# A change to a kernel

A Trainium2 kernel in raw Bass. Each change is traced through the code before it is run; then its result is given, and at the end why.

## The inputs

From the reference program:

~~~python
kernel_name = 'mk_conv_seq_d1_conv_nchw256_r4_f70084'
_drawn_inputs = setup_inputs
def setup_inputs(seed: int=0):
    np.random.seed(seed)
    _w = jnp.asarray
    def _rec_inputs():
        import jax
        import jax.numpy as jnp
        _gk = jax.random.key(seed)
        x = -0.0002091 + 1 * jax.random.normal(jax.random.fold_in(_gk, 1), (32, 64, 56, 56), jnp.float32)
        return x
    x = _rec_inputs()
    def _L0_conv_setup():
        import jax, jax.numpy as jnp
        import numpy as np
        EPS = 1e-05
        def _conv3x3(x, w, stride=1):
            return jax.lax.conv_general_dilated(x, w, window_strides=(stride, stride), padding=((1, 1), (1, 1)), dimension_numbers=('NCHW', 'OIHW', 'NCHW'))
        def _bn(x, gamma, beta, mean, var):
            inv = gamma * jax.lax.rsqrt(var + EPS)
            return x * inv[None, :, None, None] + (beta - mean * inv)[None, :, None, None]
        key = jax.random.key(seed)
        ks = jax.random.split(key, 11)
        N, C, H, W = (32, 64, 56, 56)
        x = jax.random.normal(ks[0], (N, C, H, W), dtype=jnp.float32)
        fan = C * 9
        w1 = jax.random.normal(ks[1], (C, C, 3, 3), dtype=jnp.float32) / np.sqrt(fan)
        w2 = jax.random.normal(ks[2], (C, C, 3, 3), dtype=jnp.float32) / np.sqrt(fan)
        g1 = jax.random.uniform(ks[3], (C,), dtype=jnp.float32, minval=0.5, maxval=1.5)
        b1 = jax.random.normal(ks[4], (C,), dtype=jnp.float32) * 0.1
        m1 = jax.random.normal(ks[5], (C,), dtype=jnp.float32) * 0.1
        v1 = jax.random.uniform(ks[6], (C,), dtype=jnp.float32, minval=0.5, maxval=1.5)
        g2 = jax.random.uniform(ks[7], (C,), dtype=jnp.float32, minval=0.5, maxval=1.5)
        b2 = jax.random.normal(ks[8], (C,), dtype=jnp.float32) * 0.1
        m2 = jax.random.normal(ks[9], (C,), dtype=jnp.float32) * 0.1
        v2 = jax.random.uniform(ks[10], (C,), dtype=jnp.float32, minval=0.5, maxval=1.5)
        return {'x': x, 'w1': w1, 'g1': g1, 'b1': b1, 'm1': m1, 'v1': v1, 'w2': w2, 'g2': g2, 'b2': b2, 'm2': m2, 'v2': v2}
    _L0_conv_all = _L0_conv_setup()
    _L0_conv_in = {k: v for k, v in _L0_conv_all.items() if k in ('w1', 'g1', 'b1', 'm1', 'v1', 'w2', 'g2', 'b2', 'm2', 'v2')}
    del _L0_conv_all
    return {'x': x, 'L0_conv_w1': _L0_conv_in['w1'], 'L0_conv_g1': _L0_conv_in['g1'], 'L0_conv_b1': _L0_conv_in['b1'], 'L0_conv_m1': _L0_conv_in['m1'], 'L0_conv_v1': _L0_conv_in['v1'], 'L0_conv_w2': _L0_conv_in['w2'], 'L0_conv_g2': _L0_conv_in['g2'], 'L0_conv_b2': _L0_conv_in['b2'], 'L0_conv_m2': _L0_conv_in['m2'], 'L0_conv_v2': _L0_conv_in['v2']}
def setup_inputs(seed=0):
    import zlib
    import numpy as np
    out = dict(_drawn_inputs(seed))
    spreads = {}
    factors = {}
    for name, (base, spread) in spreads.items():
        noise = np.random.default_rng([zlib.crc32(name.encode()), seed]).standard_normal(out[name].shape)
        drawn = base * np.exp(spread * noise) if base else spread * noise
        out[name] = jnp.asarray(drawn.astype(out[name].dtype))
    for name, factor in factors.items():
        out[name] = (out[name] * factor).astype(out[name].dtype)
    return out
~~~

## The kernel

This version passes the check below. Lines that stand in the diff are not repeated here, as marked.

~~~python
from contextlib import ExitStack
import concourse.bass as bass
from concourse import mybir
F32 = mybir.dt.float32
F32R = mybir.dt.float32r
ALU = mybir.AluOpType
ACT = mybir.ActivationFunctionType
EPS = 1e-5
# ... lines 9 to 16 stand in the diff
    H, W = ROWS, COLUMNS
    P = 2 * C
    NQ = H // 2
    NP = NQ + 1
    WQ = W // 2
    assert P == 128 and N % 4 == 0 and N > 8
    HALF1 = ((0, (NP + 1) // 2), ((NP + 1) // 2, NP))
    HALF2 = ((0, NQ // 2), (NQ // 2, NQ))
    MAXN = HALF1[0][1] * WQ
    HPLANE = NP * (WQ + 1) + 1
    XPLANE = NQ * (WQ + 1) + 1
    RUN = NQ * (WQ + 1)
    with ExitStack() as ctx:
        def sb(name, shape, dt=F32):
            return ctx.enter_context(nc.sbuf_tensor(name, shape, dt))
        def sem(name):
            return ctx.enter_context(nc.semaphore(name))
        x_sb = sb("x_sb", [P, XBUFS, 2 * (XPLANE + 1)])
        x_outer = sb("x_outer", [P, 2, RUN])
        x_inner = sb("x_inner", [P, TBUFS, 2, RUN])
        x_hi = sb("x_hi", [P, 2, 4, NQ, WQ], F32R)
        x_lo = sb("x_lo", [P, 2, 4, NQ, WQ], F32R)
        hidden = sb("hidden", [P, 2 * (HPLANE + 1)])
        t_inner = sb("t_inner", [P, 2, NP, WQ])
        t_outer = sb("t_outer", [P, 2, NP, WQ])
        ti_hi = sb("ti_hi", [P, 2, NP, WQ], F32R)
        ti_lo = sb("ti_lo", [P, 2, NP, WQ], F32R)
        h_hi = sb("h_hi", [P, 2, 2, NP, WQ], F32R)
        h_lo = sb("h_lo", [P, 2, 2, NP, WQ], F32R)
# ... lines 46 to 62 stand in the diff
        psum = ctx.enter_context(nc.psum_tensor("psum", [P, 2, 4, 512], F32))
# ... lines 64 to 83 stand in the diff
        xhi_ready = {"inner": sem("xhi_inner"), "outer": sem("xhi_outer")}
        xlo_ready = {"inner": sem("xlo_inner"), "outer": sem("xlo_outer")}
        th_ready, hhi_ready, hlo_ready = (
            {which: sem(f"{what}_{which}") for which in ("t1", "t2", "outer")} for what in ("th", "hhi", "hlo"))
        inner = {1: sem("inner1"), 2: sem("inner2")}
        z_ready = {1: sem("z1_ready"), 2: sem("z2_ready")}
        res_ready = sem("res_ready")
        joined = {1: sem("joined1"), 2: sem("joined2")}
        outer = {1: sem("outer1"), 2: sem("outer2")}
        hidden_ready = sem("hidden_ready")
        out_ready = sem("out_ready")
        stored = [sem("stored_a"), sem("stored_b")]
        x_rows = x.rearrange("n p c r -> n (p c) r")
        out_rows = out.rearrange("n p c s (h r) -> n (p c) h s r", h=2)
        hid_data = hidden[:, 0:2 * (HPLANE + 1)].rearrange("p (s r) -> p s r", s=2)[:, :, 0:NP * (WQ + 1)] \
            .rearrange("p s (r c) -> p s r c", c=WQ + 1)
        hid_cols = hidden[:, 0:2 * HPLANE].rearrange("p (s r) -> p s r", s=2)[:, :, 0:NP * (WQ + 1)] \
            .rearrange("p s (r c) -> p s r c", c=WQ + 1)
        def wait(eng, semaphore, value):
            if isinstance(value, int) and value <= 0:
# ... lines 104 to 110 stand in the diff
                    step(turn * 4 + (2 + k), (2 + k) % 4)
            for s in range(N - 6, N + 2):
                step(s, s % 4)
        def is_step(s, number):
# ... lines 115 to 123 stand in the diff
                done[0] += 1
                ins.then_inc(semaphore, 1)
# ... lines 126 to 168 stand in the diff
            full, places = (x_outer[:], slice(0, 2)) if which == "outer" else (x_inner[:, k], slice(2, 4))
            return full.rearrange("p s (j c) -> p s j c", c=WQ + 1)[:, :, :, 0:WQ], places
        def x_part(t, k, places):
            return t[:, k % 2, places]
        def until(n, k):
            return (n - k % 2) * 8 + 16
        def hidden_rows(half):
            return slice(0, NP) if half is None else slice(*HALF1[half])
        def hidden_parts(which, b, half=None):
            rows = hidden_rows(half)
            if which != "outer":
# ... lines 180 to 185 stand in the diff
            eng.dma_start(x_sb[:, k % XBUFS, :], x_rows[n]).then_inc(x_in[k % XBUFS], 16)
        block = ctx.enter_context(nc.Block())
        @block.sync
        def _(sp):
            def store(n, half):
                wait(sp, out_ready, 2 * n + half + 1)
# ... lines 192 to 203 stand in the diff
                    wait(sp, tx_ready["outer"], s + 3 - XBUFS)
                    load(sp, s + 2, k + 2)
                if there_is(s, s - 2):
                    store(s - 2, 0)
                    store(s - 2, 1)
                if not isinstance(s, int) or 0 <= s < N - 3:
                    wait(sp, res_ready, 2 * s)
                    load_even(s + 3, (k + 3) % 4)
            run(sp, step)
            for half in range(2):
# ... lines 214 to 261 stand in the diff
                cells = runs(x_sb[:, k % XBUFS], 0, XPLANE + 1).rearrange("p s (j c) -> p s j c", c=WQ + 1)
# ... lines 263 to 275 stand in the diff
            def join(conv, n, half, before):
                r0, r1 = (HALF1, HALF2)[conv - 1][half]
                width = (r1 - r0) * WQ
                dve.wait_ge(z_ready[conv], 2 * n + half + 1)
                dve.wait_ge(inner[conv], 2 * (2 * n + half) + 2)
                wait(dve, *((hidden_ready if before[0] == 1 else out_ready), 2 * before[1] + half + 1))
                t1 = psum[:, half, SUM_T1, 0:width].unsqueeze(1).broadcast_to((P, 2, width))
                nc.vector.tensor_tensor(psum[:, half, EVEN:ODD + 1, 0:width], t1, z[:, half, :, 0:width],
                                        ALU.add).then_inc(joined[conv], 1)
# ... lines 285 to 296 stand in the diff
                rows = hidden_rows(half)
                wait(dve, hlo_ready["outer"], n)
                nc.vector.tensor_tensor(t_outer[:, :, rows], hid_cols[:, :, rows, 0:WQ],
# ... lines 300 to 306 stand in the diff
                ka, kl = (k + 1) % 4, (k + 3) % 4
                if is_step(s, N):
                    sum_hidden(N - 1, 0)
                    difference_hidden(N - 1, 0)
                    outer_hidden(N - 1, 0)
                    split_hidden("t1", N - 1, kl % 2, 0)
                    split_hidden("t2", N - 1, kl % 2, 0)
                    sum_hidden(N - 1, 1)
                    difference_hidden(N - 1, 1)
                    join(2, N - 2, 1, before_conv2(N - 2))
                    split_hidden("outer", N - 1, kl % 2, 0)
                    outer_hidden(N - 1, 1)
                    split_hidden("t1", N - 1, kl % 2, 1)
                    split_hidden("t2", N - 1, kl % 2, 1)
                    join(2, N - 1, 0, before_conv2(N - 1))
                    split_hidden("outer", N - 1, kl % 2, 1)
                    return
                if last:
                    sum_hidden(s - 1)
                if there_is(s, s - 2):
# ... lines 327 to 337 stand in the diff
                if now:
                    join(1, s, 1, (2, s - 2))
                if ahead:
# ... lines 341 to 377 stand in the diff
            def residual(n, k, half):
                j0, j1 = HALF2[half]
                width = (j1 - j0) * WQ
                before = before_conv2(n)
                act.wait_ge(joined[before[0]], 2 * before[1] + half + 1)
                for i, bank, share in ((0, SUM_T1, 0.5), (1, SUM_T2, -0.5)):
                    ins = nc.scalar.activation(psum[:, half, bank, 0:width].rearrange("p (j q) -> p j q", q=WQ),
                                               x_full("inner", k)[0][:, i, j0:j1], ACT.Copy, scale=share)
                ins.then_inc(res_ready, 1)
            def high_hidden(which, n, b, half=None):
                full, hi, _ = hidden_parts(which, b, half)
                act.wait_ge(th_ready[which], n + 1 + (half or 0))
                wait(act, *((inner[2], 4 * n) if which != "outer" else (outer[2], 2 * (n - 1))))
                nc.scalar.activation(hi, full, ACT.Copy).then_inc(hhi_ready[which], 1)
            def copy_sum(conv, n, half):
                r0, r1 = (HALF1, HALF2)[conv - 1][half]
# ... lines 394 to 404 stand in the diff
                wait(act, th_ready["outer"], n)
                src = psum[:, half, EVEN:ODD + 1, 0:(k1 - k0) * WQ].rearrange("p s (r q) -> p s r q", q=WQ)
                if half == 0:
                    relu(slice(0, C), 0, src[:, :, 0, :])
                    relu(slice(0, P), slice(1, k1), src[:, :, 1:, :]).then_inc(hidden_ready, 1)
                else:
                    end = k1 - k0 - 1
                    relu(slice(C, P), NP - 1, src[:, :, end, :])
                    relu(slice(0, P), slice(k0, NP - 1), src[:, :, 0:end, :]).then_inc(hidden_ready, 1)
            def relu_out(n, half):
                j0, j1 = HALF2[half]
                act.wait_ge(outer[2], 2 * n + half + 1)
                wait(act, stored[half], 16 * n)
                nc.scalar.activation(out_sb[:, half], psum[:, half, EVEN:ODD + 1, 0:(j1 - j0) * WQ],
                                     ACT.Relu).then_inc(out_ready, 1)
            def step(s, k):
                ahead, now, last = there_is(s, s + 1), there_is(s, s), there_is(s, s - 1)
                ka, kl = (k + 1) % 4, (k + 3) % 4
                if is_step(s, N):
                    residual(N - 1, kl, 0)
                    high_hidden("t1", N - 1, kl % 2, 0)
                    high_hidden("t2", N - 1, kl % 2, 0)
                    relu_hidden(N - 1, 1)
                    high_hidden("outer", N - 1, kl % 2, 0)
                    relu_out(N - 2, 0)
                    copy_sum(2, N - 1, 0)
                    high_hidden("t1", N - 1, kl % 2, 1)
                    high_hidden("t2", N - 1, kl % 2, 1)
                    residual(N - 1, kl, 1)
                    high_hidden("outer", N - 1, kl % 2, 1)
                    relu_out(N - 2, 1)
# ... lines 436 to 457 stand in the diff
                if there_is(s, s - 2):
                    relu_out(s - 2, 1)
                if last:
                    high_hidden("outer", s - 1, kl % 2)
# ... lines 462 to 472 stand in the diff
                    high_x("outer", s + 1, ka)
                if last:
                    copy_sum(2, s - 1, 1)
            run(act, step)
        @block.tensor
        def _(pe):
            def sum_products(conv, half, i, bank, passes, onto):
                r0, r1 = (HALF1, HALF2)[conv - 1][half]
                width = (r1 - r0) * WQ
                whole = 1 - half if conv == 1 else 0
                todo = [(far, t, w) for far in (whole, 1 - whole) for t, w in passes]
                for at, (far, t, w) in enumerate(todo):
                    j0, j1 = r0 + far, r1 + far
                    skipped = 0
# ... lines 487 to 499 stand in the diff
                    hi, lo = x_hi[:, b, place], x_lo[:, b, place]
                elif i in (1, 2):
                    hi, lo = ti_hi[:, i - 1], ti_lo[:, i - 1]
                else:
# ... lines 504 to 518 stand in the diff
                for bank in (EVEN, ODD):
                    nc.tensor.matmul(psum[:, half, bank, 0:MAXN], hidden[:, 0:P], hidden[:, 0:MAXN],
                                     start=True, stop=True).then_inc(bits_set, 1)
# ... lines 522 to 528 stand in the diff
                    for half in range(2):
# ... lines 530 to 538 stand in the diff
                    if store:
# ... lines 540 to 553 stand in the diff
    import numpy as np
    import concourse.bacc as bacc
    from concourse.bass_utils import run_bass_kernel_spmd
    given = {name: np.asarray(a) for name, a in inputs.items()}
    batch, channels, height, width = given["x"].shape
    planes = np.transpose(given["x"].reshape(batch, channels, height // 2, 2, width // 2, 2), (0, 3, 1, 5, 2, 4))
    even = np.pad(planes[:, :, :, 0], ((0, 0),) * 4 + ((0, 1),)).reshape(batch, 2, channels, -1)
# ... lines 561 to 573 stand in the diff
    out = nc.dram_tensor("out_dram", (batch, 2, channels, 2, height * width // 4), F32, kind="ExternalOutput").ap()
    residual_block(nc, dram["x"], dram["w1"], dram["w2"], dram["params"], out)
    result = run_bass_kernel_spmd(nc, [{f"{name}_dram": a for name, a in arrays.items()}], core_ids=[0])
    found = result.results[0]["out_dram"].reshape(batch, 2, channels, 2, height // 2, width // 2)
    return np.ascontiguousarray(np.transpose(found, (0, 2, 4, 1, 5, 3))).reshape(batch, channels, height, width)
~~~

## The check

Each version is built for the chip and then run in the instruction-level simulator with its race detector on. The run must end, and the outputs must be finite and agree with the reference within bounds. A version can fail by a data race, a semaphore race, a deadlock, NaN or inf, wrong values, a read of memory that it has not written, or a refusal by the build. The simulator fills memory that was never written with NaN and refuses most reads of bytes that still belong to an earlier tile.

## Change 1, to the kernel above

~~~diff
--- before.py
+++ after.py
@@ -9,8 +9,10 @@
 XBUFS = 2
 ROWS, COLUMNS = 56, 56
 TBUFS = 4
+X_BLOCKS = ((0, 0, 1, 0), (0, 1, 0, 0), (0, 1, 1, 1), (1, 0, 0, 1), (1, 0, 1, 2), (1, 1, 0, 2))
+HID_BLOCKS = ((0, 0, 0, 1), (0, 0, 1, 0), (0, 1, 0, 0), (1, 0, 1, 2), (1, 1, 0, 2), (1, 1, 1, 1))
 OUTER = {1: {3: 0, 0: 1}, 2: {3: 0, 0: 1}}
-WARM_UP = 5
+WARM_UP = 2
 EVEN, ODD, SUM_T1, SUM_T2 = range(4)
 def residual_block(nc, x, w1, w2, params, out):
     N, _, C, _ = x.shape
@@ -46,17 +48,16 @@
         z = sb("z", [P, 2, 2, MAXN])
         out_sb = sb("out_sb", [P, 2, 2, (NQ // 2) * WQ])
         spare = {1: z[:].rearrange("p h s r -> p (h s r)"), 2: out_sb[:].rearrange("p h s r -> p (h s r)")}
-        def scratch(conv, at, kinds):
-            size = kinds * 3 * C
-            return spare[conv][:, at:at + size].rearrange("p (k h c) -> p k h c", k=kinds, h=3)
-        w_raw = {conv: scratch(conv, 0, 3) for conv in (1, 2)}
-        bn = sb("bn", [P, 8 + 4 * C])
-        var = sb("var", [P, 2 + 2 * C])
-        inv = sb("inv", [P, 2 + 2 * C])
-        tmp = sb("tmp", [P, 2 + 2 * C])
+        w_raw = {conv: spare[conv][:, 0:6 * P].rearrange("p (k f c) -> p k f c", k=3, f=2) for conv in (1, 2)}
+        w_sum = {conv: spare[conv][:, 6 * P:8 * P].rearrange("p (f c) -> p f c", f=2) for conv in (1, 2)}
+        COLS = 2 + C
+        bn = sb("bn", [P, 2 * COLS + 4])
+        gamma = bn[:, COLS:2 * COLS]
+        var = sb("var", [P, COLS])
+        inv = sb("inv", [P, COLS])
+        tmp = sb("tmp", [P, COLS])
+        half_inv = sb("half_inv", [P, COLS])
         bias = sb("bias", [P, 2])
-        g_t = {conv: scratch(conv, 9 * C, 4) for conv in (1, 2)}
-        g_sum = {conv: scratch(conv, 21 * C, 1)[:, 0] for conv in (1, 2)}
         wmat = {1: sb("w1_mat", [P, 4, 2, P]), 2: sb("w2_mat", [P, 4, 2, P])}
         w_hi = {1: sb("w1_hi", [P, 4, 2, P], F32R), 2: sb("w2_hi", [P, 4, 2, P], F32R)}
         w_lo = {1: sb("w1_lo", [P, 4, 2, P], F32R), 2: sb("w2_lo", [P, 4, 2, P], F32R)}
@@ -64,20 +65,19 @@
         x_in = [sem(f"x_in{i}") for i in range(XBUFS)]
         w_in = {1: sem("w1_in"), 2: sem("w2_in")}
         bn_in = sem("bn_in")
-        mat_zeroed = sem("mat_zeroed")
         zeroed = sem("zeroed")
         bits_set = sem("bits_set")
+        bn_step = sem("bn_step")
         var_ready = sem("var_ready")
         std_ready = sem("std_ready")
         inv_ready = sem("inv_ready")
-        bn_step = {1: sem("bn_step1"), 2: sem("bn_step2")}
-        scale_ready = {1: sem("scale1_ready"), 2: sem("scale2_ready")}
         bias_ready = sem("bias_ready")
+        w2_scaled = sem("w2_scaled")
         prep = {1: sem("prep1"), 2: sem("prep2")}
         outer_taps = {1: sem("outer_taps1"), 2: sem("outer_taps2")}
-        sets = ("inner1", "outer1", "all2")
-        mat_filled, mat_ready, whi_ready, wlo_ready = (
-            {which: sem(f"{what}_{which}") for which in sets} for what in ("filled", "mat", "whi", "wlo"))
+        whi_ready = {1: sem("whi1"), 2: sem("whi2")}
+        wlo_ready = {1: sem("wlo1"), 2: sem("wlo2")}
+        first_sum = sem("first_sum")
         even_in = [sem(f"even_in{i}") for i in range(TBUFS)]
         summed = [sem(f"summed{i}") for i in range(TBUFS)]
         tx_ready = {"inner": sem("tx_inner"), "outer": sem("tx_outer")}
@@ -104,7 +104,7 @@
                 return
             eng.wait_ge(semaphore, value)
         def run(eng, step):
-            for s in (-1, 0, 1):
+            for s in (0, 1):
                 step(s, s % 4)
             with eng.Fori(0, (N - 8) // 4) as turn:
                 for k in range(4):
@@ -115,9 +115,6 @@
             return isinstance(s, int) and s == number
         def there_is(s, image):
             return not isinstance(s, int) or 0 <= image < N
-        X_BLOCKS = ((0, 0, 1, 0), (0, 1, 0, 0), (0, 1, 1, 1), (1, 0, 0, 1), (1, 0, 1, 2), (1, 1, 0, 2))
-        HID_BLOCKS = ((0, 0, 0, 1), (0, 0, 1, 0), (0, 1, 0, 0), (1, 0, 1, 2), (1, 1, 0, 2), (1, 1, 1, 1))
-        FILTERS = {"inner1": (1, slice(1, 3)), "outer1": (1, slice(0, 4, 3)), "all2": (2, slice(0, 4))}
         def chain(eng, semaphore):
             done = [0]
             def after(ins):
@@ -126,43 +123,24 @@
                 eng.wait_ge(semaphore, done[0])
             return after
         def double_inner_filters(eng, conv, after):
-            w, g, total = w_raw[conv], g_t[conv], g_sum[conv]
-            after(eng.tensor_tensor(total[:], w[:, :, 0, :], w[:, :, 2, :], ALU.add))
-            eng.tensor_tensor(g[:, 1], total[:], w[:, :, 1, :], ALU.add)
-            after(eng.tensor_tensor(g[:, 2], total[:], w[:, :, 1, :], ALU.subtract))
+            w, mat, total = w_raw[conv], wmat[conv], w_sum[conv]
+            after(eng.tensor_tensor(total, w[:, 0], w[:, 2], ALU.add))
+            eng.tensor_tensor(mat[:, 2], total, w[:, 1], ALU.subtract).then_inc(prep[conv], 1)
+            eng.tensor_tensor(mat[:, 1], total, w[:, 1], ALU.add).then_inc(prep[conv], 1)
         def double_outer_filters(conv):
-            nc.scalar.wait_ge(w_in[conv], 16)
-            nc.scalar.activation(g_t[conv][:, 0], w_raw[conv][:, :, 0, :], ACT.Copy, scale=2.0)
-            nc.scalar.activation(g_t[conv][:, 3], w_raw[conv][:, :, 2, :], ACT.Copy,
+            nc.scalar.activation(wmat[conv][:, 0], w_raw[conv][:, 0], ACT.Copy, scale=2.0)
+            nc.scalar.activation(wmat[conv][:, 3], w_raw[conv][:, 2], ACT.Copy,
                                  scale=-2.0).then_inc(outer_taps[conv], 1)
-        def fill_matrix(copy, which, blocks):
-            conv, filters = FILTERS[which]
-            for far, ki, mo, kh in blocks:
-                half = slice(ki * C, ki * C + C)
-                ins = copy(wmat[conv][half, filters, far, mo * C:mo * C + C], g_t[conv][half, filters, kh, :])
-            ins.then_inc(mat_filled[which], 1)
-        def scale_matrix(eng, which):
-            conv, filters = FILTERS[which]
-            eng.wait_ge(mat_filled[which], 1)
-            eng.wait_ge(scale_ready[conv], 1)
-            part = wmat[conv][:, filters].rearrange("p i f (s c) -> p i (f s) c", c=C)
-            row = inv[:, 2 + (conv - 1) * C:2 + conv * C]
-            scale = row.unsqueeze(1).unsqueeze(1).broadcast_to((P, part.shape[1], 4, C))
-            eng.tensor_tensor(part, part, scale, ALU.mult).then_inc(mat_ready[which], 1)
-        def high_weights(which):
-            conv, part = FILTERS[which]
-            nc.scalar.wait_ge(mat_ready[which], 1)
-            nc.scalar.activation(w_hi[conv][:, part], wmat[conv][:, part], ACT.Copy).then_inc(whi_ready[which], 1)
-        def low_weights(eng, which):
-            conv, part = FILTERS[which]
-            eng.wait_ge(whi_ready[which], 1)
-            eng.tensor_tensor(w_lo[conv][:, part], wmat[conv][:, part], w_hi[conv][:, part].bitcast(F32),
-                              ALU.subtract).then_inc(wlo_ready[which], 1)
-        def newton_step(eng, after, part):
-            after(eng.tensor_tensor(tmp[:, part], inv[:, part], inv[:, part], ALU.mult))
-            after(eng.tensor_tensor(tmp[:, part], tmp[:, part], var[:, part], ALU.mult))
-            after(eng.tensor_scalar(tmp[:, part], tmp[:, part], -0.5, 1.5, ALU.mult, ALU.add))
-            after(eng.tensor_tensor(inv[:, part], inv[:, part], tmp[:, part], ALU.mult))
+        def high_weights(conv):
+            nc.scalar.wait_ge(prep[conv], 3)
+            nc.scalar.wait_ge(outer_taps[conv], 1)
+            nc.scalar.activation(w_hi[conv][:], wmat[conv][:], ACT.Copy).then_inc(whi_ready[conv], 1)
+        def low_weights(eng, conv):
+            eng.wait_ge(whi_ready[conv], 1)
+            eng.tensor_tensor(w_lo[conv][:], wmat[conv][:], w_hi[conv][:].bitcast(F32),
+                              ALU.subtract).then_inc(wlo_ready[conv], 1)
+        def landed(n, k):
+            return (n - k) * (16 // TBUFS) + (16 if k else 0)
         def runs(cells, first, step):
             return cells[:, first:first + 2 * step].rearrange("p (s r) -> p s r", s=2)[:, :, 0:RUN]
         def x_full(which, k):
@@ -180,6 +158,8 @@
                 i = ("t1", "t2").index(which)
                 return t_inner[:, i, rows], ti_hi[:, i, rows], ti_lo[:, i, rows]
             return t_outer[:, :, rows], h_hi[:, b, :, rows], h_lo[:, b, :, rows]
+        def splits(which, n):
+            return n + 1 if which == "outer" else n
         def before_conv2(n):
             return (2, n - 1) if isinstance(n, int) and n == N - 1 else (1, n + 1)
         def load(eng, n, k):
@@ -192,12 +172,11 @@
                 sp.dma_start(out_rows[n][:, half], out_sb[:, half]).then_inc(stored[half], 16)
             def load_even(n, k):
                 sp.dma_start(x_inner[:, k, 0], x_rows[n][:, 0:RUN]).then_inc(even_in[k], 16)
+            load(sp, 0, 0)
             sp.dma_start(bn[:], params).then_inc(bn_in, 16)
-            load(sp, 0, 0)
-            load_even(0, 0)
+            load_even(1, 1)
+            load(sp, 1, 1)
             sp.dma_start(w_raw[2], w2).then_inc(w_in[2], 16)
-            load(sp, 1, 1)
-            load_even(1, 1)
             load_even(2, 2)
             def step(s, k):
                 if not isinstance(s, int) or 0 <= s < N - 2:
@@ -214,48 +193,56 @@
                 sp.wait_ge(stored[half], 16 * N)
         @block.gpsimd
         def _(pool):
-            nc.gpsimd.memset(wmat[1][:], 0.0).then_inc(mat_zeroed, 1)
             nc.gpsimd.memset(hidden[:], 0.0).then_inc(zeroed, 1)
-            nc.gpsimd.memset(wmat[2][:], 0.0).then_inc(mat_zeroed, 1)
             def add_odd(n, k):
-                pool.wait_ge(even_in[k], (n - k) * (16 // TBUFS) + 16)
+                pool.wait_ge(even_in[k], landed(n, k))
                 odd = x_rows[n][:, XPLANE + 1:XPLANE + 1 + RUN]
                 pool.dma_start(x_inner[:, k, 0], odd, accum_op=ALU.add).then_inc(summed[k], 16)
-            add_odd(0, 0)
-            after, row = chain(pool, bn_step[2]), slice(2 + C, 2 + 2 * C)
-            pool.wait_ge(inv_ready, 2)
-            newton_step(pool, after, row)
-            after(pool.tensor_tensor(inv[:, row], inv[:, row], bn[:, 8 + C:8 + 2 * C], ALU.mult))
-            pool.tensor_scalar(inv[:, row], inv[:, row], 0.5, None, ALU.mult).then_inc(scale_ready[2], 1)
-            scale_matrix(pool, "inner1")
-            scale_matrix(pool, "outer1")
-            after = chain(pool, prep[2])
+            after = chain(pool, bn_step)
+            pool.wait_ge(std_ready, 1)
+            pool.wait_ge(inv_ready, 1)
+            after(pool.tensor_tensor(tmp[:], inv[:], inv[:], ALU.mult))
+            after(pool.tensor_tensor(tmp[:], tmp[:], var[:], ALU.mult))
+            after(pool.tensor_scalar(tmp[:], tmp[:], -0.5, 1.5, ALU.mult, ALU.add))
+            after(pool.tensor_tensor(inv[:], inv[:], tmp[:], ALU.mult))
+            after(pool.tensor_tensor(inv[:], inv[:], gamma, ALU.mult))
+            pool.tensor_scalar(half_inv[:], inv[:], 0.5, None, ALU.mult)
+            after(pool.tensor_tensor(bias[:], bn[:, 2 * COLS + 2:], inv[:, 0:2], ALU.mult))
+            pool.tensor_tensor(bias[:], bn[:, 2 * COLS:2 * COLS + 2], bias[:], ALU.subtract).then_inc(bias_ready, 1)
+            add_odd(1, 1)
             pool.wait_ge(w_in[2], 16)
-            double_inner_filters(pool, 2, after)
-            scale_matrix(pool, "all2")
+            pool.wait_ge(bn_step, 6)
+            part = w_raw[2].rearrange("p k f (s c) -> p (k f) s c", c=C)
+            scale = half_inv[:, 2:].unsqueeze(1).unsqueeze(1).broadcast_to((P, 6, 2, C))
+            pool.tensor_tensor(part, part, scale, ALU.mult).then_inc(w2_scaled, 1)
+            pool.wait_ge(w2_scaled, 1)
+            double_inner_filters(pool, 2, chain(pool, prep[2]))
             def step(s, k):
-                if is_step(s, 0):
-                    low_weights(pool, "all2")
                 if there_is(s, s + 2):
                     add_odd(s + 2, (k + 2) % 4)
             run(pool, step)
         @block.vector
         def _(dve):
+            dve.wait_ge(bn_in, 16)
+            nc.vector.tensor_scalar(var[:], bn[:, 0:COLS], EPS, None, ALU.add).then_inc(var_ready, 1)
             dve.wait_ge(w_in[1], 16)
             double_inner_filters(dve, 1, chain(dve, prep[1]))
-            dve.wait_ge(mat_zeroed, 1)
-            fill_matrix(nc.vector.tensor_copy, "inner1", X_BLOCKS)
-            after, part, row = chain(dve, bn_step[1]), slice(0, 2 + C), slice(2, 2 + C)
+            def first_x():
+                dve.wait_ge(x_in[0], 16)
+                cells = runs(x_sb[:, 0], 0, XPLANE + 1).rearrange("p s (j c) -> p s j c", c=WQ + 1)
+                planes = x_full("inner", 0)[0]
+                nc.vector.tensor_tensor(planes[:, 1], cells[:, 1, :, 0:WQ], cells[:, 0, :, 0:WQ],
+                                        ALU.subtract).then_inc(tx_ready["inner"], 1)
+                nc.vector.tensor_tensor(planes[:, 0], cells[:, 0, :, 0:WQ], cells[:, 1, :, 0:WQ],
+                                        ALU.add).then_inc(first_sum, 1)
+                cells = x_sb[:, 0, 0:2 * XPLANE].rearrange("p (s r) -> p s r", s=2)[:, :, 0:RUN] \
+                    .rearrange("p s (j c) -> p s j c", c=WQ + 1)
+                nc.vector.tensor_tensor(t_outer[:, :, 0:NQ], cells[:, :, :, 0:WQ], cells[:, :, :, 1:WQ + 1],
+                                        ALU.subtract).then_inc(tx_ready["outer"], 1)
             dve.wait_ge(std_ready, 1)
-            nc.vector.reciprocal(inv[:, part], inv[:, part]).then_inc(inv_ready, 1)
-            nc.vector.reciprocal(inv[:, 2 + C:], inv[:, 2 + C:]).then_inc(inv_ready, 1)
-            dve.wait_ge(inv_ready, 1)
-            newton_step(dve, after, part)
-            nc.vector.tensor_tensor(inv[:, 0:2], inv[:, 0:2], bn[:, 0:2], ALU.mult)
-            after(nc.vector.tensor_tensor(inv[:, row], inv[:, row], bn[:, 8:8 + C], ALU.mult))
-            nc.vector.tensor_scalar(inv[:, row], inv[:, row], 0.5, None, ALU.mult).then_inc(scale_ready[1], 1)
-            after(nc.vector.tensor_tensor(bias[:], bn[:, 6:8], inv[:, 0:2], ALU.mult))
-            nc.vector.tensor_tensor(bias[:], bn[:, 4:6], bias[:], ALU.subtract).then_inc(bias_ready, 1)
+            nc.vector.reciprocal(inv[:], inv[:]).then_inc(inv_ready, 1)
+            first_x()
+            low_weights(dve, 1)
             def difference_x(n, k):
                 dve.wait_ge(x_in[k % XBUFS], until(n, k))
                 wait(dve, res_ready, 2 * (n - TBUFS) + 2)
@@ -263,13 +250,13 @@
                 nc.vector.tensor_tensor(x_full("inner", k)[0][:, 1], cells[:, 1, :, 0:WQ], cells[:, 0, :, 0:WQ],
                                         ALU.subtract).then_inc(tx_ready["inner"], 1)
             def outer_x(n, k):
-                wait(dve, xlo_ready["outer"], n)
+                wait(dve, xlo_ready["outer"], n - 1)
                 cells = x_sb[:, k % XBUFS]
                 nc.vector.tensor_tensor(x_outer[:], runs(cells, 0, XPLANE), runs(cells, 1, XPLANE),
                                         ALU.subtract).then_inc(tx_ready["outer"], 1)
             def split_x(which, n, k):
                 full, places = x_full(which, k)
-                dve.wait_ge(xhi_ready[which], n + 1)
+                dve.wait_ge(xhi_ready[which], n)
                 nc.vector.tensor_tensor(x_part(x_lo, k, places), full,
                                         x_part(x_hi, k, places).bitcast(F32),
                                         ALU.subtract).then_inc(xlo_ready[which], 1)
@@ -285,12 +272,14 @@
             def sum_hidden(n, half=None):
                 rows = hidden_rows(half)
                 dve.wait_ge(hidden_ready, 2 * n + (2 if half is None else half + 1))
-                wait(dve, hlo_ready["t1"], n)
+                if is_step(n, 1):
+                    dve.wait_ge(inner[2], 4)
+                wait(dve, hlo_ready["t1"], n - 1)
                 nc.vector.tensor_tensor(t_inner[:, 0, rows], hid_data[:, 0, rows, 0:WQ], hid_data[:, 1, rows, 0:WQ],
                                         ALU.add).then_inc(th_ready["t1"], 1)
             def difference_hidden(n, half=None):
                 rows = hidden_rows(half)
-                wait(dve, hlo_ready["t2"], n)
+                wait(dve, hlo_ready["t2"], n - 1)
                 nc.vector.tensor_tensor(t_inner[:, 1, rows], hid_data[:, 1, rows, 0:WQ], hid_data[:, 0, rows, 0:WQ],
                                         ALU.subtract).then_inc(th_ready["t2"], 1)
             def outer_hidden(n, half=None):
@@ -300,7 +289,7 @@
                                         hid_cols[:, :, rows, 1:WQ + 1], ALU.subtract).then_inc(th_ready["outer"], 1)
             def split_hidden(which, n, b, half=None):
                 full, hi, lo = hidden_parts(which, b, half)
-                dve.wait_ge(hhi_ready[which], n + 1 + (half or 0))
+                dve.wait_ge(hhi_ready[which], splits(which, n) + (half or 0))
                 nc.vector.tensor_tensor(lo, full, hi.bitcast(F32), ALU.subtract).then_inc(hlo_ready[which], 1)
             def step(s, k):
                 ahead, now, last = there_is(s, s + 1), there_is(s, s), there_is(s, s - 1)
@@ -327,11 +316,13 @@
                     join(2, s - 2, 1, before_conv2(s - 2))
                 if last:
                     difference_hidden(s - 1)
+                if last and not is_step(s, 1):
                     split_hidden("t1", s - 1, kl % 2)
                 if now:
                     join(1, s, 0, (2, s - 2))
-                if last:
+                if last and not is_step(s, 1):
                     split_hidden("t2", s - 1, kl % 2)
+                if last:
                     outer_hidden(s - 1)
                 if ahead:
                     difference_x(s + 1, ka)
@@ -341,37 +332,27 @@
                     outer_x(s + 1, ka)
                 if last:
                     split_hidden("outer", s - 1, kl % 2)
-                if is_step(s, -1):
-                    low_weights(dve, "inner1")
                 if ahead:
                     split_x("inner", s + 1, ka)
                 if last:
                     join(2, s - 1, 0, before_conv2(s - 1))
-                if is_step(s, -1):
-                    low_weights(dve, "outer1")
+                if is_step(s, 1):
+                    low_weights(dve, 2)
                 if ahead:
                     split_x("outer", s + 1, ka)
             run(dve, step)
         @block.scalar
         def _(act):
             act.dma_start(w_raw[1], w1).then_inc(w_in[1], 16)
-            act.wait_ge(bn_in, 16)
-            nc.scalar.activation(var[:, 0:2], bn[:, 2:4], ACT.Copy, bias=EPS)
-            nc.scalar.activation(var[:, 2:], bn[:, 8 + 2 * C:], ACT.Copy, bias=EPS).then_inc(var_ready, 1)
             act.wait_ge(var_ready, 1)
             nc.scalar.activation(inv[:], var[:], ACT.Sqrt).then_inc(std_ready, 1)
-            def copy(to, taps):
-                return nc.scalar.activation(to, taps, ACT.Copy)
+            act.wait_ge(w_in[1], 16)
             double_outer_filters(1)
-            act.wait_ge(outer_taps[1], 1)
-            act.wait_ge(mat_zeroed, 1)
-            fill_matrix(copy, "outer1", X_BLOCKS)
-            double_outer_filters(2)
-            high_weights("inner1")
+            high_weights(1)
             def high_x(which, n, k):
                 full, places = x_full(which, k)
                 if which == "inner":
-                    act.wait_ge(summed[k], (n - k) * (16 // TBUFS) + 16)
+                    act.wait_ge(summed[k], landed(n, k))
                 act.wait_ge(tx_ready[which], n + 1)
                 wait(act, outer[1], 2 * (n - 1))
                 nc.scalar.activation(x_part(x_hi, k, places), full, ACT.Copy).then_inc(xhi_ready[which], 1)
@@ -394,11 +375,17 @@
                 width = (r1 - r0) * WQ
                 act.wait_ge(inner[conv], 2 * (2 * n + half) + 1)
                 t2 = psum[:, half, SUM_T2, 0:width]
-                nc.scalar.activation(z[:, half, 0, 0:width], t2, ACT.Identity, bias=bias[:, conv - 1:conv])
-                nc.scalar.activation(z[:, half, 1, 0:width], t2, ACT.Identity, bias=bias[:, conv - 1:conv],
-                                     scale=-1.0).then_inc(z_ready[conv], 1)
+                if conv == 1:
+                    nc.scalar.activation(z[:, half, 0, 0:width], t2, ACT.Copy)
+                    ins = nc.scalar.activation(z[:, half, 1, 0:width], t2, ACT.Copy, scale=-1.0)
+                else:
+                    nc.scalar.activation(z[:, half, 0, 0:width], t2, ACT.Identity, bias=bias[:, 1:2])
+                    ins = nc.scalar.activation(z[:, half, 1, 0:width], t2, ACT.Identity, bias=bias[:, 1:2],
+                                               scale=-1.0)
+                ins.then_inc(z_ready[conv], 1)
             def relu(rows, pairs, sums):
-                return nc.scalar.activation(hid_data[rows, :, pairs, 0:WQ], sums[rows], ACT.Relu)
+                return nc.scalar.activation(hid_data[rows, :, pairs, 0:WQ], sums[rows], ACT.Relu,
+                                            bias=bias[rows, 0:1], scale=half_inv[rows, 0:1])
             def relu_hidden(n, half):
                 k0, k1 = HALF1[half]
                 act.wait_ge(outer[1], 2 * n + half + 1)
@@ -436,22 +423,19 @@
                     copy_sum(2, N - 1, 1)
                     return
                 if is_step(s, 0):
-                    act.wait_ge(prep[2], 2)
-                    act.wait_ge(outer_taps[2], 1)
-                    act.wait_ge(mat_zeroed, 2)
-                    fill_matrix(copy, "all2", HID_BLOCKS)
                     act.wait_ge(bias_ready, 1)
                     act.wait_ge(zeroed, 1)
                 if last:
                     relu_hidden(s - 1, 1)
                 if now:
                     copy_sum(1, s, 0)
-                if last:
+                if last and not is_step(s, 1):
                     high_hidden("t1", s - 1, kl % 2)
                 if there_is(s, s - 2):
                     relu_out(s - 2, 0)
-                if last:
+                if last and not is_step(s, 1):
                     high_hidden("t2", s - 1, kl % 2)
+                if last:
                     residual(s - 1, kl, 0)
                 if now:
                     copy_sum(1, s, 1)
@@ -462,11 +446,11 @@
                     copy_sum(2, s - 1, 0)
                     residual(s - 1, kl, 1)
                 if is_step(s, 0):
-                    high_weights("all2")
+                    act.wait_ge(w2_scaled, 1)
+                    double_outer_filters(2)
+                    high_weights(2)
                 if ahead:
                     high_x("inner", s + 1, ka)
-                if is_step(s, -1):
-                    high_weights("outer1")
                 if now:
                     relu_hidden(s, 0)
                 if ahead:
@@ -487,13 +471,18 @@
                     if conv == 1:
                         skipped = max(1 - j0, 0)
                         j0, j1 = max(j0, 1) - 1, min(j1, NQ + 1) - 1
-                    moving = t[:, j0:j1, :].rearrange("p r q -> p (r q)")
                     first = skipped * WQ
-                    ins = nc.tensor.matmul(psum[:, half, bank, first:first + (j1 - j0) * WQ],
-                                           w[:, i, far, :], moving,
+                    sums = psum[:, half, bank, first:first + (j1 - j0) * WQ].rearrange("p (r q) -> p r q", q=WQ)
+                    ins = nc.tensor.matmul(sums, w[:, i, far, :], t[:, j0:j1, 0:WQ],
                                            start=not onto and at == 0, stop=at == len(todo) - 1,
                                            skip_group_check=onto)
                 return ins
+            def whole_passes(conv, i):
+                if conv == 2:
+                    return ((t_inner[:, i - 1], wmat[2]),)
+                if i in (1, 2):
+                    return ((x_inner[:, 0, i - 1].rearrange("p (j c) -> p j c", c=WQ + 1), wmat[1]),)
+                return ((t_outer[:, OUTER[1][i]], wmat[1]),)
             def passes_of(conv, i, b):
                 if conv == 1:
                     place = (OUTER[1] | {1: 2, 2: 3})[i]
@@ -504,15 +493,23 @@
                     hi, lo = h_hi[:, b, OUTER[2][i]], h_lo[:, b, OUTER[2][i]]
                 return (hi, w_hi[conv]), (hi, w_lo[conv]), (lo, w_hi[conv])
             def inner_products_2(n, half, more=0):
-                pe.wait_ge(hlo_ready["t1"], n + 1 + more)
-                pe.wait_ge(hlo_ready["t2"], n + 1 + more)
+                first = is_step(n, 0)
+                if first:
+                    pe.wait_ge(th_ready["t1"], 1)
+                    pe.wait_ge(th_ready["t2"], 1)
+                else:
+                    pe.wait_ge(hlo_ready["t1"], n + more)
+                    pe.wait_ge(hlo_ready["t2"], n + more)
                 pe.wait_ge(res_ready, 2 * n + half + 1)
-                sum_products(2, half, 2, SUM_T2, passes_of(2, 2, 0), True).then_inc(inner[2], 1)
-                sum_products(2, half, 1, SUM_T1, passes_of(2, 1, 0), True).then_inc(inner[2], 1)
+                sum_products(2, half, 2, SUM_T2, whole_passes(2, 2) if first else passes_of(2, 2, 0),
+                             True).then_inc(inner[2], 1)
+                sum_products(2, half, 1, SUM_T1, whole_passes(2, 1) if first else passes_of(2, 1, 0),
+                             True).then_inc(inner[2], 1)
             def outer_products(conv, n, b, half):
                 pe.wait_ge(joined[conv], 2 * n + half + 1)
                 for i, bank in ((0, EVEN), (3, ODD)):
-                    ins = sum_products(conv, half, i, bank, passes_of(conv, i, b), True)
+                    passes = whole_passes(1, i) if conv == 1 and is_step(n, 0) else passes_of(conv, i, b)
+                    ins = sum_products(conv, half, i, bank, passes, True)
                 ins.then_inc(outer[conv], 1)
             pe.wait_ge(zeroed, 1)
             for half in range(2):
@@ -522,7 +519,6 @@
             for _ in range(WARM_UP):
                 nc.tensor.matmul(psum[:, 1, ODD, 0:MAXN], hidden[:, 0:P], hidden[:, 0:MAXN],
                                  start=True, stop=True).then_inc(bits_set, 1)
-            pe.wait_ge(wlo_ready["inner1"], 1)
             def step(s, k):
                 now, last, store = there_is(s, s), there_is(s, s - 1), there_is(s, s - 2)
                 if is_step(s, N):
@@ -530,9 +526,24 @@
                         outer_products(2, N - 2, k % 2, half)
                         inner_products_2(N - 1, half, half)
                     return
+                if is_step(s, 0):
+                    pe.wait_ge(prep[1], 2)
+                    pe.wait_ge(tx_ready["inner"], 1)
+                    for half in range(2):
+                        sum_products(1, half, 2, SUM_T2, whole_passes(1, 2), False).then_inc(inner[1], 1)
+                        if half == 0:
+                            pe.wait_ge(prep[1], 3)
+                            pe.wait_ge(first_sum, 1)
+                        sum_products(1, half, 1, SUM_T1, whole_passes(1, 1), False).then_inc(inner[1], 1)
+                    pe.wait_ge(outer_taps[1], 1)
+                    pe.wait_ge(tx_ready["outer"], 1)
+                    for half in range(2):
+                        outer_products(1, 0, 0, half)
+                    pe.wait_ge(wlo_ready[1], 1)
+                    return
                 for half in range(2):
                     if now:
-                        pe.wait_ge(xlo_ready["inner"], s + 1)
+                        pe.wait_ge(xlo_ready["inner"], s)
                         wait(pe, joined[2], 2 * (s - 2) + half + 1)
                         for i, bank in ((2, SUM_T2), (1, SUM_T1)):
                             sum_products(1, half, i, bank, passes_of(1, i, k % 2), False).then_inc(inner[1], 1)
@@ -540,14 +551,14 @@
                         pe.wait_ge(hlo_ready["outer"], s if is_step(s, N + 1) else s - 1)
                         outer_products(2, s - 2, k % 2, half)
                 if is_step(s, 1):
-                    pe.wait_ge(wlo_ready["all2"], 1)
+                    pe.wait_ge(prep[2], 3)
+                if is_step(s, 2):
+                    pe.wait_ge(wlo_ready[2], 1)
                 for half in range(2):
                     if last:
                         inner_products_2(s - 1, half)
-                    if is_step(s, 0):
-                        pe.wait_ge(wlo_ready["outer1"], 1)
                     if now:
-                        pe.wait_ge(xlo_ready["outer"], s + 1)
+                        pe.wait_ge(xlo_ready["outer"], s)
                         outer_products(1, s, k % 2, half)
             run(pe, step)
 def kernel(**inputs):
@@ -561,13 +572,19 @@
     odd = np.pad(planes[:, :, :, 1], ((0, 0),) * 4 + ((1, 0),)).reshape(batch, 2, channels, -1)
     between = ((0, 0),) * 3
     arrays = {"x": np.concatenate([np.pad(even, between + ((0, 1),)), np.pad(odd, between + ((0, 3),))], axis=3)}
-    for layer in (1, 2):
+    for layer, blocks in ((1, X_BLOCKS), (2, HID_BLOCKS)):
         w = np.transpose(given[f"L0_conv_w{layer}"], (1, 2, 3, 0))
-        arrays[f"w{layer}"] = np.ascontiguousarray(np.concatenate([w, w]))
-    columns = np.stack([given[f"L0_conv_{name}{layer}"] for name in "gvbm" for layer in (1, 2)], axis=1)
-    columns = np.concatenate([columns, columns])
-    row = np.concatenate([given[f"L0_conv_{name}{layer}"] for name in "gv" for layer in (1, 2)])
-    arrays["params"] = np.concatenate([columns, np.broadcast_to(row, (len(columns), len(row)))], axis=1)
+        placed = np.zeros((2, channels, 3, 2, 2, channels), w.dtype)
+        for far, ki, mo, kh in blocks:
+            placed[ki, :, :, far, mo, :] = w[:, kh]
+        arrays[f"w{layer}"] = placed.reshape(2 * channels, 3, 2, 2 * channels)
+    def columns(name):
+        two = np.stack([given[f"L0_conv_{name}{layer}"] for layer in (1, 2)], axis=1)
+        return np.concatenate([two, two])
+    def row(name):
+        return np.broadcast_to(given[f"L0_conv_{name}2"], (2 * channels, channels))
+    arrays["params"] = np.concatenate([columns("v"), row("v"), columns("g"), row("g"), columns("b"), columns("m")],
+                                      axis=1)
     nc = bacc.Bacc("TRN2", target_bir_lowering=False, num_devices=1)
     dram = {name: nc.dram_tensor(f"{name}_dram", a.shape, mybir.dt.from_np(a.dtype), kind="ExternalInput").ap()
              for name, a in arrays.items()}
~~~

### Trace

1. Hunks in order.
- Constants: `X_BLOCKS`/`HID_BLOCKS` become module level and `WARM_UP` becomes 2.
- Buffers: `w_raw` is [P,3,2,P] and `w_sum` [P,2,P], both in `z`/`out_sb`. `bn`, `var`, `inv`, `tmp` have new widths; `half_inv` is new.
- Semaphores: `bn_step`, `w2_scaled`, `first_sum`, and per-conv `whi_ready`/`wlo_ready`.
- `run`: static steps 0 and 1, no step -1.
- Helpers: filters go straight into `wmat`; `landed` and `splits` are new.
- SP loads: order changes, no even load of image 0.
- Pool: Newton step, bias, scaling of `w_raw[2]`.
- DVE: `first_x`, `low_weights(dve, 1)` early, `low_weights(dve, 2)` in step 1, shifted counts.
- ACT: conv 1 scale and bias move into `relu`; conv 2 weights are prepared in step 0.
- PE: `whole_passes` for image 0, a special step 0, new waits.
- Host: placed weights and a new params order.

2. Spaces and layout. `NP`=29, `WQ`=28, `MAXN`=15*28=420. `z` has 1680 elements, `out_sb` 2*2*392=1568, and scratch needs 8*128=1024, so both fit. `COLS`=66 and `bn` has 136 columns: v 2+64, g 2+64, b 2, m 2. `bn[:, 2*COLS:2*COLS + 2]` is beta and the rest is mean. The indices agree with the host.

3. Arithmetic. Conv 1 uses filters total±w1, 2*w0 and -2*w2 unscaled, and `relu` applies `half_inv` column 0 with bias b-m*inv. Formerly the half scale was in the weights and the bias in `z`, so the values agree. Conv 2 scales `w_raw[2]` by `half_inv[:, 2:]`, whose 64 columns repeat over s. Agreement again.

4. Chain on Pool. Five `after` calls end with inv*gamma; `half_inv` carries no increment; the bias product is the sixth. `pool.wait_ge(bn_step, 6)` is met by an instruction behind `half_inv`. Each Q7 core finishes its share in order, and completion needs all eight, so `half_inv` is written. ACT takes `bias_ready`, later still. `var` and `bn` reach Pool through `std_ready`, `var_ready` and `bn_in`.

5. Does scratch die before `z` is written? `copy_sum(1, 0, 0)` on ACT follows `high_weights(1)`, which waits `prep[1]` 3 and `outer_taps[1]` 1. `out_sb` is written by `relu_out(0, 0)` in step 2, after `high_weights(2)` waited `prep[2]` 3. Both lifetimes end in time.

6. `first_x`. Even cells start at 0 and odd data at `XPLANE + 1`=814. The outer view starts its second plane at 813, on the zero pad, and gives odd(c-1)-odd(c), as `outer_x` does. It writes rows 0..27 of `t_outer`; conv 1 clips j to 0..28. PE waits `tx_ready["inner"]` 1, `first_sum` 1 and `tx_ready["outer"]` 1. No unwritten cell is read.

7. Counts. `landed(4, 0)`=16, `landed(1, 1)`=16, `landed(5, 1)`=32; slot 0 first gets a DMA for image 4. `xhi_ready` reaches 1 for image 1 and `split_x` waits n=1; PE waits `xlo_ready` s. Hidden t1/t2 splits start at image 1, with `splits` giving n; outer keeps n+1. In step N, halves wait N-1 and N, and PE waits `n + more`. These fit. Start-up waits: ACT needs prep[1], DVE needs whi[1], PE needs wlo[1] only at the end of its step 0, and Pool needs std and inv. No cycle appears.

8. What is s in step 2? `run` makes 0 and 1 Python ints, then `eng.Fori` builds `turn * 4 + (2 + k)`. N=32, so steps 2..25 are loop expressions. `is_step` demands `isinstance(s, int)`. Therefore `if is_step(s, 2)` on PE never emits its wait, nor does `if is_step(n, 1)` in `sum_hidden`, because n=s-1 is an expression there.

9. Does the lost `inner[2]` wait matter? `sum_hidden(1)` overwrites `t_inner`, read by PE's whole passes for image 0. It waits `hidden_ready` 4, hence `relu_hidden(1, 1)` and `outer[1]` 4. In PE step 1 both `inner_products_2(0, half)` precede the last `outer_products(1, 1, ...)`, and the Trainium skill's TensorE page says that matmuls complete in program order. The overwrite is covered. `t_outer` is likewise safe: `outer_hidden(0)` follows `sum_hidden(0)`, which needs `outer[1]` 2.

10. Does the lost `wlo_ready[2]` wait matter? `w_lo[2]` is written only by `low_weights(dve, 2)` in DVE step 1, directly after `join(2, s - 1, 0, ...)` and before `split_x("outer", 2)`. The first PE use of conv 2 split weights is `outer_products(2, 0, ..., 0)` in step 2, since image 0's inner products take `wmat[2]`. PE waits on the way:
- `xlo_ready["outer"]` 1 in step 1 (image 1, DVE step 0);
- `xlo_ready["inner"]` 2 in step 2 (image 2, before the join);
- `joined[2]` 1 (the join just before `low_weights`);
- `hlo_ready["outer"]` 1 (before the join);
- `joined[2]` 1 again in `outer_products`.

All are met by DVE instructions ahead of `low_weights(dve, 2)`. Only half 1 asks for `joined[2]` 2, from DVE step 2.

11. Could another engine supply the order? `w_hi[2]` is ordered: ACT writes it in step 0 before `high_x("inner", 1)`, whose split PE awaits. No ACT instruction waits on `wlo_ready[2]`. Even an integer step 2 would place that wait after the store loop holding `outer_products(2, 0, ...)`, too late. PE's read of `w_lo[2]` in half 0 is thus unordered with the DVE write.

12. Does timing hide it? `low_weights` is 1024 fp32 elements, about 1.2 µs at one element per cycle, issued right behind the join. PE first runs conv 1 for image 2, half 0: twelve matmuls of about 400 columns. The written data would probably be there, so values may come out right; the missing edge remains on every schedule and a happens-before detector sees it.

13. Remaining places. `t[:, j0:j1, 0:WQ]` on `x_inner` steps 29 per row within one partition, which is legal, and the output stays in one bank (at most 420 of 512). `load_even(4, 0)` waits `res_ready` 2, after image 0's residual, itself behind its PE reads. Start flags keep one group per SUM bank.

14. Weighing: counts, layout and values hold. The one fault is the unordered read of `w_lo[2]` against `low_weights(dve, 2)`, certain by the semaphores though perhaps not by overlap in time. The forecast is a data race reported in SBUF.

Verdict before the run: it fails with a data race (chance of passing: 12 in 100).

### Result

The version failed with a data race.

~~~text
RaceCondition: Single-core race (core 0)
READ(w2_lo) without proper synchronization with prior op WRITE(w2_lo) which is DVE instruction #26, but this READ is only synchronized with DVE instructions through #25.
Prior Instruction I-397 : DVE TensorTensor wait:S[whi2]>=1 out=[dt.float32r@w2_lo_set:[[1024, 128], [1, 1024]]] in=[dt.float32@w2_mat_set:[[1024, 128], [1, 1024]], dt.float32@w2_hi_set:[[1024, 128], [1, 1024]]] op=AluOpType.subtract  update:S[wlo2]++1
Current Instruction I-1770 :  PE Matmult out=[dt.float32@psum_set:[[4096, 128], [1, 392]]] in=[dt.float32r@h_hi_set+812:[[3248, 128], [1, 392]], dt.float32r@w2_lo_set:[[1024, 128], [1, 128]]] start_tensor_calc=False stop_tensor_calc=False tile_size=(128, 128) tile_position=(0, 0) 
~~~

## Trying a fix

Step 10 of the trace found this fault: I-397, DVE instruction #26, is `low_weights(dve, 2)`; I-1770 is PE's `w2_lo` read, ordered only through #25. The wait belongs at the end of integer step 1, behind both `outer_products(1, 1, ...)`. `sum_hidden` holds step 8's same slip.

~~~diff
--- before.py
+++ after.py
@@ -273,6 +273,5 @@
                 rows = hidden_rows(half)
                 dve.wait_ge(hidden_ready, 2 * n + (2 if half is None else half + 1))
-                if is_step(n, 1):
-                    dve.wait_ge(inner[2], 4)
+                wait(dve, inner[2], 4 * n)
                 wait(dve, hlo_ready["t1"], n - 1)
                 nc.vector.tensor_tensor(t_inner[:, 0, rows], hid_data[:, 0, rows, 0:WQ], hid_data[:, 1, rows, 0:WQ],
@@ -553,6 +552,4 @@
                 if is_step(s, 1):
                     pe.wait_ge(prep[2], 3)
-                if is_step(s, 2):
-                    pe.wait_ge(wlo_ready[2], 1)
                 for half in range(2):
                     if last:
@@ -561,4 +558,6 @@
                         pe.wait_ge(xlo_ready["outer"], s)
                         outer_products(1, s, k % 2, half)
+                if is_step(s, 1):
+                    pe.wait_ge(wlo_ready[2], 1)
             run(pe, step)
 def kernel(**inputs):
~~~

The wait is now emitted before any step 2 read of `w_lo[2]`. DVE's join ahead of `low_weights(dve, 2)` needs `hidden_ready` 3, hence `outer[1]` 3, which PE has issued by then, so no deadlock appears. Images before n give `inner[2]` exactly 4n increments, all from earlier PE steps. The remaining risk is a second race in the loop or tail that the first one hid; a pass is likely. Chance of passing: 85 in 100.

The patched version passed the check.

The run confirms that the moved wait supplies the missing order; the patched version was not run on a chip. It cures the fault and keeps the change. Conv 1 of image 2 now also waits for `low_weights(dve, 2)`, though it does not read `w_lo[2]`. `wait(dve, inner[2], 4 * n)` is not needed for the cure: step 9 found image 1 covered, and for later images PE reads `ti_hi` and `ti_lo`, not `t_inner`. It was not tested alone. No other printed guard tests an integer step inside the `Fori`.

## Why change 1 failed

A read of what another engine wrote needs a wait, or a chain of waits, that reaches the write: the rule comes from the message and from the Trainium skill's architecture page on independent engines. Before the change, `pe.wait_ge(wlo_ready["all2"], 1)` in integer step 1 gave this order. Twelve conv 1 matmuls after the join may hide the write on a chip (not run), but nothing guarantees it.

The trace in hindsight. Steps 8, 10 and 11 decided it: the dead guard, the last DVE instruction that PE is ordered behind, and the misplaced wait. Recounting 24 loop steps (2 to 25), `XPLANE` 813, 136 columns of `bn`, `hidden_ready` 4 and the twelve matmuls agrees with the code. Step 12's overlap estimate rests on assumed timing; the result settles that the detector objects to the missing edge, and leaves the chip's timing open. Step 9 rightly closed the lost `inner[2]` wait through `outer[1]` 4; the patched version emits that wait for every image after the first, and its pass shows no second fault that this check reports.

To carry over. When a one-off wait is guarded by a step number, check that this step is unrolled with a Python int and that the wait stands above the first read, then find the last writer-side instruction that the reader's other waits really cover.
